# Start-up credits for the flow-control semaphores of the bidirectional GRU scan kernel, with the matching wait values on all engines

A Trainium2 kernel in raw Bass, reviewed for correctness before it was run.

## The reference

~~~python
import numpy as np
import jax
import jax.numpy as jnp
def _softmax(x, axis=-1):
    return jax.nn.softmax(x, axis=axis)
def _gelu(x):
    return jax.nn.gelu(x, approximate=True)
def _silu(x):
    return jax.nn.silu(x)
def _sigmoid(x):
    return jax.nn.sigmoid(x)
def _layernorm(x, axis=-1, eps=1e-5):
    m = jnp.mean(x, axis=axis, keepdims=True)
    v = jnp.var(x, axis=axis, keepdims=True)
    return (x - m) / jnp.sqrt(v + eps)
def _scatter_add(tgt, idx, src, axis=0):
    return tgt.at[idx].add(src)
def _segment_sum(src, seg, n):
    return jax.ops.segment_sum(src, seg, n)
kernel_name = 'mk_conv_preact_d1_conv_nchw192_ee3bb5'
def setup_inputs(seed: int = 0):
    np.random.seed(seed)
    _w = jnp.asarray
    def _rec_inputs():
        import jax
        import jax.numpy as jnp
        _gk = jax.random.key(seed)
        x = -0.0002221 + 1 * jax.random.normal(jax.random.fold_in(_gk, 1), (8, 192, 128, 128), jnp.float32)
        return x
    x = _rec_inputs()
    def _L0_conv_setup():
        import jax, jax.numpy as jnp
        import numpy as np
        B, C, H, W, D = (8, 192, 128, 128, 64)
        def _gru_scan(seq, W_ih, W_hh, b_ih, b_hh):
            N, T, Dh = (seq.shape[0], seq.shape[1], W_hh.shape[1])
            x_gates = jnp.einsum('ntd,gd->ntg', seq, W_ih) + b_ih
            h0 = jnp.zeros((N, Dh), seq.dtype)
            def step(h, xg):
                hg = h @ W_hh.T + b_hh
                xr, xz, xn = jnp.split(xg, 3, axis=-1)
                hr, hz, hn = jnp.split(hg, 3, axis=-1)
                r = jax.nn.sigmoid(xr + hr)
                z = jax.nn.sigmoid(xz + hz)
                n = jnp.tanh(xn + r * hn)
                h_new = (1.0 - z) * n + z * h
                return (h_new, h_new)
            _, hs = jax.lax.scan(step, h0, jnp.swapaxes(x_gates, 0, 1))
            return jnp.swapaxes(hs, 0, 1)
        def _scan_direction(x, Wi, bi, W_ih, W_hh, b_ih, b_hh, Wo, bo, transpose, reverse):
            b, c, h, w = x.shape
            xs = jnp.transpose(x, (0, 3, 2, 1)) if transpose else jnp.transpose(x, (0, 2, 3, 1))
            if reverse:
                xs = xs[:, :, ::-1, :]
            A, T = (xs.shape[1], xs.shape[2])
            seq = xs.reshape(b * A, T, c) @ Wi.T + bi
            hs = _gru_scan(seq, W_ih, W_hh, b_ih, b_hh)
            out = hs @ Wo.T + bo
            out = out.reshape(b, A, T, c)
            if reverse:
                out = out[:, :, ::-1, :]
            return jnp.transpose(out, (0, 3, 2, 1)) if transpose else jnp.transpose(out, (0, 3, 1, 2))
        key = jax.random.key(seed)
        ks = jax.random.split(key, 9)
        s = 0.1
        return {'x': jax.random.normal(ks[0], (B, C, H, W), jnp.float32), 'Wi': jax.random.normal(ks[1], (D, C), jnp.float32) * s, 'bi': jax.random.normal(ks[2], (D,), jnp.float32) * s, 'W_ih': jax.random.normal(ks[3], (3 * D, D), jnp.float32) * s, 'W_hh': jax.random.normal(ks[4], (3 * D, D), jnp.float32) * s, 'b_ih': jax.random.normal(ks[5], (3 * D,), jnp.float32) * s, 'b_hh': jax.random.normal(ks[6], (3 * D,), jnp.float32) * s, 'Wo': jax.random.normal(ks[7], (C, D), jnp.float32) * s, 'bo': jax.random.normal(ks[8], (C,), jnp.float32) * s}
    _L0_conv_all = _L0_conv_setup()
    _L0_conv_in = {k: v for k, v in _L0_conv_all.items() if k in ('Wi', 'bi', 'W_ih', 'W_hh', 'b_ih', 'b_hh', 'Wo', 'bo', )}
    del _L0_conv_all
    return {
        "x": x,
        "L0_conv_Wi": _L0_conv_in["Wi"],
        "L0_conv_bi": _L0_conv_in["bi"],
        "L0_conv_W_ih": _L0_conv_in["W_ih"],
        "L0_conv_W_hh": _L0_conv_in["W_hh"],
        "L0_conv_b_ih": _L0_conv_in["b_ih"],
        "L0_conv_b_hh": _L0_conv_in["b_hh"],
        "L0_conv_Wo": _L0_conv_in["Wo"],
        "L0_conv_bo": _L0_conv_in["bo"],
    }
def reference(x, L0_conv_Wi, L0_conv_bi, L0_conv_W_ih, L0_conv_W_hh, L0_conv_b_ih, L0_conv_b_hh, L0_conv_Wo, L0_conv_bo):
    import jax
    import jax.numpy as jnp
    def _L0_conv_ref(x, Wi, bi, W_ih, W_hh, b_ih, b_hh, Wo, bo):
        import jax, jax.numpy as jnp
        import numpy as np
        B, C, H, W, D = (8, 192, 128, 128, 64)
        def _gru_scan(seq, W_ih, W_hh, b_ih, b_hh):
            N, T, Dh = (seq.shape[0], seq.shape[1], W_hh.shape[1])
            x_gates = jnp.einsum('ntd,gd->ntg', seq, W_ih) + b_ih
            h0 = jnp.zeros((N, Dh), seq.dtype)
            def step(h, xg):
                hg = h @ W_hh.T + b_hh
                xr, xz, xn = jnp.split(xg, 3, axis=-1)
                hr, hz, hn = jnp.split(hg, 3, axis=-1)
                r = jax.nn.sigmoid(xr + hr)
                z = jax.nn.sigmoid(xz + hz)
                n = jnp.tanh(xn + r * hn)
                h_new = (1.0 - z) * n + z * h
                return (h_new, h_new)
            _, hs = jax.lax.scan(step, h0, jnp.swapaxes(x_gates, 0, 1))
            return jnp.swapaxes(hs, 0, 1)
        def _scan_direction(x, Wi, bi, W_ih, W_hh, b_ih, b_hh, Wo, bo, transpose, reverse):
            b, c, h, w = x.shape
            xs = jnp.transpose(x, (0, 3, 2, 1)) if transpose else jnp.transpose(x, (0, 2, 3, 1))
            if reverse:
                xs = xs[:, :, ::-1, :]
            A, T = (xs.shape[1], xs.shape[2])
            seq = xs.reshape(b * A, T, c) @ Wi.T + bi
            hs = _gru_scan(seq, W_ih, W_hh, b_ih, b_hh)
            out = hs @ Wo.T + bo
            out = out.reshape(b, A, T, c)
            if reverse:
                out = out[:, :, ::-1, :]
            return jnp.transpose(out, (0, 3, 2, 1)) if transpose else jnp.transpose(out, (0, 3, 1, 2))
        p = (Wi, bi, W_ih, W_hh, b_ih, b_hh, Wo, bo)
        right = _scan_direction(x, *p, transpose=False, reverse=False)
        down = _scan_direction(x, *p, transpose=True, reverse=False)
        left = _scan_direction(x, *p, transpose=False, reverse=True)
        up = _scan_direction(x, *p, transpose=True, reverse=True)
        return (right + down + left + up) / 4.0
    def _gn(v, G=32, eps=1e-5):
        B_, C_, H_, W_ = v.shape
        g = v.reshape(B_, G, C_ // G, H_, W_)
        m = jnp.mean(g, axis=(2, 3, 4), keepdims=True)
        s = jnp.var(g, axis=(2, 3, 4), keepdims=True)
        return ((g - m) / jnp.sqrt(s + eps)).reshape(v.shape)
    def _ln_c(v, eps=1e-6):
        m = jnp.mean(v, axis=1, keepdims=True)
        s = jnp.var(v, axis=1, keepdims=True)
        return (v - m) / jnp.sqrt(s + eps)
    def _ln_t(v, eps=1e-5):
        m = jnp.mean(v, axis=-1, keepdims=True)
        s = jnp.var(v, axis=-1, keepdims=True)
        return (v - m) / jnp.sqrt(s + eps)
    def _to_tokens(v):
        B_, C_, H_, W_ = v.shape
        return v.reshape(B_, C_, H_ * W_).transpose(0, 2, 1)
    def _from_tokens(t, like):
        B_, C_, H_, W_ = like.shape
        return t.transpose(0, 2, 1).reshape(B_, C_, H_, W_)
    x = x + _L0_conv_ref(_gn(x), L0_conv_Wi, L0_conv_bi, L0_conv_W_ih, L0_conv_W_hh, L0_conv_b_ih, L0_conv_b_hh, L0_conv_Wo, L0_conv_bo)
    return x
_drawn_inputs = setup_inputs
def setup_inputs(seed=0):
    import zlib
    import numpy as np
    out = dict(_drawn_inputs(seed))
    spreads = {}
    factors = {}
    for name, (base, spread) in spreads.items():
        noise = np.random.default_rng([zlib.crc32(name.encode()), seed]).standard_normal(out[name].shape)
        drawn = base * np.exp(spread * noise) if base else spread * noise
        out[name] = jnp.asarray(drawn.astype(out[name].dtype))
    for name, factor in factors.items():
        out[name] = (out[name] * factor).astype(out[name].dtype)
    return out
~~~

## The kernel before

This version passed the check below.

~~~python
import concourse.bass as bass
from concourse import mybir
from contextlib import ExitStack
def gru_scan_2d_kernel(nc: bass.Bass, x, wi_t, bi, w_ih_t, w_hh_t, b_ih, b_hh, wo_t, bo,
                       avg_part, sel_low, sel_high_a, sel_high_b, out):
    fp32 = mybir.dt.float32
    ALU = mybir.AluOpType
    ACT = mybir.ActivationFunctionType
    B, C, HH, WW = x.shape
    D = wi_t.shape[1]
    P = 128
    GROUPS = 32
    EPS = 1e-5
    PX = HH * WW
    PAIRS = B // 2
    T = WW
    N = HH
    N2 = 2 * N
    TILE = 512
    TILES = PX // TILE
    XSLOTS = 4
    OSLOTS = 2
    CLOW = P
    CHIGH = C - CLOW
    SPART = C * PX // P
    CHUNK = 768
    CPI = SPART // CHUNK
    BNF = CHUNK // 2
    NSTAT = 2 * CPI
    UN = 4
    N_WEIGHT_LOADS = 6 + 2 * (5 + 3 * 4)
    assert CPI * UN == T and CHIGH == D == 64 and HH == WW == P
    x_px = x.rearrange("b c h w -> b c (h w)")
    out_px = out.rearrange("b c h w -> b c (h w)")
    x_flat = x.rearrange("b c h w -> b (c h w)").rearrange("b (p m) -> b p m", p=P)
    ctx = ExitStack()
    with ctx:
        def sb(name, shape, dt=fp32):
            return ctx.enter_context(nc.sbuf_tensor(name, shape, dt))
        def sem(name):
            return ctx.enter_context(nc.semaphore(name))
        seq = sb("seq", [P, PX])
        hsum = sb("hsum", [P, PX])
        xt = sb("xt", [P, XSLOTS, 3, TILE])
        ot = sb("ot", [P, OSLOTS, 3, TILE])
        sx = sb("sx", [P, 2, CHUNK])
        bn = sb("bn", [P, 2, NSTAT * 6])
        h = sb("h", [P, 2, 2, N2])
        r = sb("r", [P, 2, N2])
        z = sb("z", [P, 2, N2])
        t1 = sb("t1", [P, 2, N2])
        t2 = sb("t2", [P, 2, N2])
        n = sb("n", [P, 2, N2])
        d = sb("d", [P, 2, N2])
        e = sb("e", [P, 2, N2])
        wi_low = sb("wi_low", [P, D])
        wi_high = sb("wi_high", [P, P])
        wa = sb("wa", [P, D])
        wb = sb("wb", [P, D])
        wc = sb("wc", [P, P])
        wx = sb("wx", [P, 3, P])
        wh = sb("wh", [P, 3, P])
        wo_a = sb("wo_a", [P, P])
        wo_b = sb("wo_b", [P, P])
        wo_c = sb("wo_c", [P, P])
        s_avg = sb("s_avg", [P, P])
        s_low = sb("s_low", [P, P])
        s_ha = sb("s_ha", [P, P])
        s_hb = sb("s_hb", [P, P])
        bih = sb("bih", [P, 3])
        bhh = sb("bhh", [P, 3])
        brz = sb("brz", [P, 2])
        bi2 = sb("bi2", [P, 1])
        bo_low = sb("bo_low", [P, 1])
        bo_high = sb("bo_high", [P, 1])
        mv = sb("mv", [P, 2, 2])
        sm = sb("sm", [P, 12, 3])
        bseq = sb("bseq", [P, 1])
        bank = [ctx.enter_context(nc.psum_tensor(f"bank{i}", [P, TILE], fp32)) for i in range(8)]
        rx_ps = [bank[0], bank[3]]
        hn_ps = [bank[1], bank[4]]
        z_ps = [bank[2], bank[5]]
        fin_ps = [bank[0:3], bank[3:6]]
        proj_ps = bank[6:8]
        stat_ps = bank[6]
        w_loaded = sem("w_loaded")
        w_zeroed = sem("w_zeroed")
        w_ready = sem("w_ready")
        x_loaded = [sem(f"x_loaded{i}") for i in range(XSLOTS)]
        x_finished = sem("x_finished")
        out_stored = [sem(f"out_stored{i}") for i in range(OSLOTS)]
        sx_loaded = [sem(f"sx_loaded{i}") for i in range(2)]
        sx_used = [sem(f"sx_used{i}") for i in range(2)]
        stat_dve = sem("stat_dve")
        stat_pe = sem("stat_pe")
        stat_sd = sem("stat_sd")
        seq_ready = sem("seq_ready")
        proj_ready = sem("proj_ready")
        fin_ready = sem("fin_ready")
        pre_r = [sem(f"pre_r{c}") for c in range(2)]
        pre_n = [sem(f"pre_n{c}") for c in range(2)]
        pre_z = [sem(f"pre_z{c}") for c in range(2)]
        r_ready = [sem(f"r_ready{c}") for c in range(2)]
        z_ready = [sem(f"z_ready{c}") for c in range(2)]
        t1_ready = [sem(f"t1_ready{c}") for c in range(2)]
        t2_ready = [sem(f"t2_ready{c}") for c in range(2)]
        n_ready = [sem(f"n_ready{c}") for c in range(2)]
        d_ready = [sem(f"d_ready{c}") for c in range(2)]
        e_ready = [sem(f"e_ready{c}") for c in range(2)]
        h_ready = [sem(f"h_ready{c}") for c in range(2)]
        h_added = [sem(f"h_added{c}") for c in range(2)]
        hsum_zeroed = sem("hsum_zeroed")
        H1 = T + 1
        NSD = 17
        NSP = 3
        seq_hw = seq[:, :].rearrange("p (h w) -> p h w", w=WW)
        hsum_hw = hsum[:, :].rearrange("p (h w) -> p h w", w=WW)
        def pixels(view, c, back, t):
            s = (T - 1) - t if back else t
            if c == 0:
                return view[:, :, bass.ds(s, 1)].rearrange("p h w -> p (h w)")
            return view[:, bass.ds(s, 1), :].rearrange("p h w -> p (h w)")
        block = ctx.enter_context(nc.Block())
        @block.sync
        def _(sp):
            loads = [(wi_low[:, :], wi_t[0:CLOW, :]), (s_avg[:, :], avg_part), (s_low[:, :], sel_low),
                     (s_ha[:, :], sel_high_a), (s_hb[:, :], sel_high_b)]
            bo_col = bo.rearrange("(c o) -> c o", o=1)
            bi_col = bi.rearrange("(c o) -> c o", o=1)
            loads.append((bo_low[:, :], bo_col[0:CLOW, :]))
            sp.wait_ge(w_zeroed, 1)
            for k in range(2):
                half = slice(k * D, (k + 1) * D)
                loads += [(wi_high[half, half], wi_t[CLOW:C, :]),
                          (wo_c[half, half], wo_t[:, CLOW:C]),
                          ((wo_a, wo_b)[k][half, :], wo_t[:, 0:CLOW]),
                          (bi2[half, :], bi_col),
                          (bo_high[half, :], bo_col[CLOW:C, :])]
                for g in range(3):
                    loads += [(wx[half, g, half], w_ih_t[:, g * D:(g + 1) * D]),
                              (wh[half, g, half], w_hh_t[:, g * D:(g + 1) * D]),
                              (bih[half, g:g + 1], b_ih.rearrange("(c o) -> c o", o=1)[g * D:(g + 1) * D, :]),
                              (bhh[half, g:g + 1], b_hh.rearrange("(c o) -> c o", o=1)[g * D:(g + 1) * D, :])]
            assert len(loads) == N_WEIGHT_LOADS
            for dst, src in loads:
                sp.dma_start(dst, src).then_inc(w_loaded, 16)
            def load_stats(pair):
                with sp.Fori(0, CPI) as i:
                    for a in range(2):
                        sp.wait_ge(sx_used[a], CPI * pair + i)
                        src = x_flat[bass.ds(2 * pair + a, 1), :, bass.ds(i * CHUNK, CHUNK)]
                        sp.dma_start(sx[:, a, :], src.rearrange("b p m -> (b p) m")).then_inc(sx_loaded[a], 16)
            def load_x(pair, i, s):
                img = 2 * pair
                px = bass.ds((i + s) * TILE, TILE)
                def src(k, lo, hi):
                    return x_px[bass.ds(img + k, 1), lo:hi, px].rearrange("b c n -> (b c) n")
                sp.dma_start(xt[:, s, 0, :], src(0, 0, CLOW)).then_inc(x_loaded[s], 16)
                sp.dma_start(xt[:, s, 1, :], src(1, 0, CLOW)).then_inc(x_loaded[s], 16)
                sp.dma_start(xt[0:D, s, 2, :], src(0, CLOW, C)).then_inc(x_loaded[s], 16)
                sp.dma_start(xt[D:P, s, 2, :], src(1, CLOW, C)).then_inc(x_loaded[s], 16)
            def pair_loads(g, stats):
                for s in range(XSLOTS):
                    sp.wait_ge(x_finished, TILES * g + s + 1)
                    load_x(g, 0, s)
                with sp.Fori(1, TILES // XSLOTS) as j:
                    i = j * XSLOTS
                    for s in range(XSLOTS):
                        sp.wait_ge(proj_ready, TILES * g + i + s - XSLOTS + 1)
                        load_x(g, i, s)
                if stats:
                    load_stats(g + 1)
                for s in range(XSLOTS):
                    sp.wait_ge(proj_ready, TILES * g + TILES - XSLOTS + s + 1)
                    load_x(g, 0, s)
                with sp.Fori(1, TILES // XSLOTS) as j:
                    i = j * XSLOTS
                    for s in range(XSLOTS):
                        sp.wait_ge(x_finished, TILES * g + i + s + 1)
                        load_x(g, i, s)
            load_stats(0)
            with sp.Fori(0, PAIRS - 1) as g:
                pair_loads(g, True)
            pair_loads(PAIRS - 1, False)
        @block.gpsimd
        def _(pool):
            for w in (wi_high, wo_a, wo_b, wo_c, wx):
                pool.memset(w[:], 0.0)
            pool.memset(wh[:], 0.0).then_inc(w_zeroed, 1)
            with pool.Fori(0, PAIRS) as g:
                with pool.Fori(0, T // 2) as j:
                    t0 = j * 2
                    pool.wait_ge(hsum_zeroed, g + 1)
                    for u in range(2):
                        for c in range(2):
                            pool.wait_ge(h_ready[c], H1 * g + t0 + u + 2)
                            pool.wait_ge(h_added[1 - c], 1 + T * g + t0 + u + c)
                            for back in range(2):
                                px = pixels(hsum_hw, c, back, t0 + u)
                                ins = pool.tensor_tensor(px, px, h[:, c, (u + 1) % 2, back * N:(back + 1) * N],
                                                         ALU.add)
                            ins.then_inc(h_added[c], 1)
        @block.scalar
        def _(act):
            with act.Fori(0, PAIRS) as g:
                act.wait_ge(stat_dve, NSD * g + 6)
                act.activation(sm[:, 1, :], sm[:, 0, :], ACT.Sqrt).then_inc(stat_sd, 1)
                act.wait_ge(stat_dve, NSD * g + NSD)
                with act.Fori(0, TILES // 2) as j:
                    i = j * 2
                    for s in range(2):
                        act.wait_ge(proj_ready, TILES * g + i + s + 1)
                        act.activation(seq[:, bass.ds((i + s) * TILE, TILE)], proj_ps[s][:, :], ACT.Identity,
                                       bias=bseq[:, 0:1]).then_inc(seq_ready, 1)
                with act.Fori(0, T) as t:
                    for c in range(2):
                        act.wait_ge(pre_r[c], T * g + t + 1)
                        act.activation(r[:, c, :], rx_ps[c][:, 0:N2], ACT.Sigmoid, bias=brz[:, 0:1])\
                           .then_inc(r_ready[c], 1)
                        act.wait_ge(pre_z[c], T * g + t + 1)
                        act.activation(z[:, c, :], z_ps[c][:, 0:N2], ACT.Sigmoid, bias=brz[:, 1:2])\
                           .then_inc(z_ready[c], 1)
                        act.wait_ge(t2_ready[c], T * g + t + 1)
                        act.activation(n[:, c, :], t2[:, c, :], ACT.Tanh, bias=bih[:, 2:3])\
                           .then_inc(n_ready[c], 1)
                def store(i, s):
                    act.wait_ge(x_finished, XSLOTS + TILES * g + i + s + 1)
                    px = bass.ds((i + s) * TILE, TILE)
                    def dst(k, lo, hi):
                        return out_px[bass.ds(2 * g + k, 1), lo:hi, px].rearrange("b c n -> (b c) n")
                    act.dma_start(dst(0, 0, CLOW), ot[:, s, 0, :]).then_inc(out_stored[s], 16)
                    act.dma_start(dst(1, 0, CLOW), ot[:, s, 1, :]).then_inc(out_stored[s], 16)
                    act.dma_start(dst(0, CLOW, C), ot[0:D, s, 2, :]).then_inc(out_stored[s], 16)
                    act.dma_start(dst(1, CLOW, C), ot[D:P, s, 2, :]).then_inc(out_stored[s], 16)
                with act.Fori(0, TILES // OSLOTS) as j:
                    i = j * OSLOTS
                    for s in range(OSLOTS):
                        store(i, s)
            for s in range(OSLOTS):
                act.wait_ge(out_stored[s], 64 * (PAIRS * TILES // OSLOTS))
        @block.tensor
        def _(pe):
            pe.wait_ge(w_loaded, 16 * N_WEIGHT_LOADS)
            pe.wait_ge(w_ready, 5)
            with pe.Fori(0, PAIRS) as g:
                pe.wait_ge(stat_dve, NSD * g + 2)
                pe.matmul(stat_ps[:, 0:2], s_avg[:, :], mv[:, :, 0], start=True, stop=True).then_inc(stat_pe, 1)
                pe.wait_ge(stat_dve, NSD * g + 5)
                pe.matmul(stat_ps[:, 8:10], s_low[:, :], mv[:, 0, :], start=True, stop=True)
                pe.matmul(stat_ps[:, 10:12], s_low[:, :], mv[:, 1, :], start=True, stop=True)
                pe.matmul(stat_ps[:, 12:14], s_ha[:, :], mv[:, 0, :], start=True, stop=False)
                pe.matmul(stat_ps[:, 12:14], s_hb[:, :], mv[:, 1, :], start=False, stop=True).then_inc(stat_pe, 1)
                pe.wait_ge(stat_dve, NSD * g + 13)
                pe.matmul(stat_ps[:, 16:17], wi_high[:, :], sm[:, 8, 2:3], start=True, stop=False,
                          skip_group_check=True)
                pe.matmul(stat_ps[0:D, 16:17], wi_low[:, :], sm[:, 8, 0:1], start=False, stop=True,
                          skip_group_check=True)
                pe.matmul(stat_ps[D:P, 16:17], wi_low[:, :], sm[:, 8, 1:2], start=False, stop=True,
                          skip_group_check=True).then_inc(stat_pe, 1)
                with pe.Fori(0, TILES // XSLOTS) as j:
                    i = j * XSLOTS
                    pe.wait_ge(stat_dve, NSD * g + NSD)
                    pe.wait_ge(x_finished, XSLOTS + TILES * g)
                    for s in range(XSLOTS):
                        pe.wait_ge(x_loaded[s], 64 * (2 * (TILES // XSLOTS) * g + 1) + 16 * i)
                        pe.wait_ge(seq_ready, TILES * g + i + s + 1)
                        ps = proj_ps[s % 2]
                        pe.matmul(ps[:, :], wc[:, :], xt[:, s, 2, :], start=True, stop=False, skip_group_check=True)
                        pe.matmul(ps[0:D, :], wa[:, :], xt[:, s, 0, :], start=False, stop=True,
                                  skip_group_check=True)
                        pe.matmul(ps[D:P, :], wb[:, :], xt[:, s, 1, :], start=False, stop=True,
                                  skip_group_check=True).then_inc(proj_ready, 1)
                with pe.Fori(0, T // 2) as j:
                    t0 = j * 2
                    pe.wait_ge(seq_ready, 2 + TILES * (g + 1))
                    for u in range(2):
                        t = t0 + u
                        for c in range(2):
                            rx, hn, zz = rx_ps[c], hn_ps[c], z_ps[c]
                            def x_part(ps, col, gate, start):
                                for back in range(2):
                                    pe.matmul(ps[:, col + back * N:col + (back + 1) * N], wx[:, gate, :],
                                              pixels(seq_hw, c, back, t), start=start and back == 0, stop=False,
                                              skip_group_check=True)
                            pe.wait_ge(z_ready[c], T * g + t)
                            x_part(zz, 0, 1, True)
                            pe.wait_ge(t2_ready[c], T * g + t)
                            x_part(rx, 0, 0, True)
                            x_part(rx, N2, 2, False)
                            pe.wait_ge(h_ready[c], H1 * g + t + 1)
                            hc = h[:, c, u, :]
                            pe.matmul(rx[:, 0:N2], wh[:, 0, :], hc, start=False, stop=True,
                                      skip_group_check=True).then_inc(pre_r[c], 1)
                            pe.matmul(hn[:, 0:N2], wh[:, 2, :], hc, start=True, stop=True,
                                      skip_group_check=True).then_inc(pre_n[c], 1)
                            pe.matmul(zz[:, 0:N2], wh[:, 1, :], hc, start=False, stop=True,
                                      skip_group_check=True).then_inc(pre_z[c], 1)
                with pe.Fori(0, TILES // 2) as j:
                    i = j * 2
                    for c in range(2):
                        pe.wait_ge(h_added[c], 1 + T * (g + 1))
                    for s in range(2):
                        pe.wait_ge(x_finished, XSLOTS - 1 + TILES * g + i + s)
                        hs = hsum[:, bass.ds((i + s) * TILE, TILE)]
                        pe.matmul(fin_ps[s][0][:, :], wo_a[:, :], hs, start=True, stop=True)
                        pe.matmul(fin_ps[s][1][:, :], wo_b[:, :], hs, start=True, stop=True)
                        pe.matmul(fin_ps[s][2][:, :], wo_c[:, :], hs, start=True, stop=True).then_inc(fin_ready, 1)
        @block.vector
        def _(dve):
            dve.memset(sm[:, 9, 0:1], 0.0).then_inc(x_finished, XSLOTS)
            dve.memset(h[:, 0, 0, :], 0.0).then_inc(h_added[0], 1)
            dve.memset(h[:, 1, 0, :], 0.0).then_inc(h_added[1], 1)
            dve.memset(sm[:, 9, 2:3], 0.0).then_inc(seq_ready, 2)
            dve.wait_ge(w_loaded, 16 * N_WEIGHT_LOADS)
            dve.tensor_tensor(brz[:, :], bih[:, 0:2], bhh[:, 0:2], ALU.add).then_inc(w_ready, 1)
            dve.tensor_scalar(wo_a[:, :], wo_a[:, :], 0.25, None, ALU.mult).then_inc(w_ready, 1)
            dve.tensor_scalar(wo_b[:, :], wo_b[:, :], 0.25, None, ALU.mult).then_inc(w_ready, 1)
            dve.tensor_scalar(wo_c[:, :], wo_c[:, :], 0.25, None, ALU.mult).then_inc(w_ready, 1)
            dve.memset(sm[:, 10, 0:1], 0.0).then_inc(w_ready, 1)
            def chunk_stats(pair, i, a):
                dve.wait_ge(sx_loaded[a], 16 * (CPI * pair + i + 1))
                for k in range(2):
                    ins = dve.bn_stats(bn[:, a, :].rearrange("p (s k) -> p s k", k=12)[:, bass.ds(i, 1), 6 * k:6 * k + 6]
                                       .rearrange("p s k -> p (s k)"), sx[:, a, k * BNF:(k + 1) * BNF])
                ins.then_inc(sx_used[a], 1)
            def scan(g, stats):
                with dve.Fori(0, T // UN) as i:
                    for u in range(UN):
                        t = UN * i + u
                        for c in range(2):
                            old, new = h[:, c, u % 2, :], h[:, c, (u + 1) % 2, :]
                            k = T * g + t + 1
                            dve.wait_ge(pre_n[c], k)
                            dve.wait_ge(r_ready[c], k)
                            dve.scalar_tensor_tensor(out=t1[:, c, :], in0=hn_ps[c][:, 0:N2],
                                                     scalar=bhh[:, 2:3], in1=r[:, c, :], op0=ALU.add,
                                                     op1=ALU.mult).then_inc(t1_ready[c], 1)
                            dve.wait_ge(t1_ready[c], k)
                            dve.tensor_tensor(t2[:, c, :], rx_ps[c][:, N2:2 * N2], t1[:, c, :], ALU.add)\
                               .then_inc(t2_ready[c], 1)
                            if stats and u == 1:
                                chunk_stats(g + 1, i, c)
                            dve.wait_ge(n_ready[c], k)
                            dve.tensor_tensor(d[:, c, :], old, n[:, c, :], ALU.subtract).then_inc(d_ready[c], 1)
                            dve.wait_ge(z_ready[c], k)
                            dve.wait_ge(d_ready[c], k)
                            dve.tensor_tensor(e[:, c, :], z[:, c, :], d[:, c, :], ALU.mult).then_inc(e_ready[c], 1)
                            dve.wait_ge(e_ready[c], k)
                            dve.wait_ge(h_added[c], T * g + t)
                            dve.tensor_tensor(new, n[:, c, :], e[:, c, :], ALU.add).then_inc(h_ready[c], 1)
            def stat_chain(g):
                base = NSD * g
                def done(k):
                    dve.wait_ge(stat_dve, base + k)
                for c in range(2):
                    dve.wait_ge(h_added[c], 1 + T * g)
                    dve.wait_ge(sx_used[c], CPI * (g + 1))
                    dve.memset(h[:, c, 0, :], 0.0).then_inc(h_ready[c], 1)
                for a in range(2):
                    dve.bn_aggr(mv[:, a, :], bn[:, a, :]).then_inc(stat_dve, 1)
                done(2)
                dve.wait_ge(stat_pe, NSP * g + 1)
                dve.tensor_tensor(sm[:, 2, 0:2], mv[:, :, 0], stat_ps[:, 0:2], ALU.subtract).then_inc(stat_dve, 1)
                done(3)
                dve.tensor_tensor(sm[:, 3, 0:2], sm[:, 2, 0:2], sm[:, 2, 0:2], ALU.mult).then_inc(stat_dve, 1)
                done(4)
                dve.tensor_tensor(mv[:, :, 1], mv[:, :, 1], sm[:, 3, 0:2], ALU.add).then_inc(stat_dve, 1)
                dve.wait_ge(stat_pe, NSP * g + 2)
                chan = stat_ps[:, 8:14].rearrange("p (i k) -> p i k", k=2)
                dve.tensor_scalar(sm[:, 0, :], chan[:, :, 1], EPS, None, ALU.add).then_inc(stat_dve, 1)
                dve.tensor_copy(sm[:, 4, :], chan[:, :, 0]).then_inc(stat_dve, 1)
                dve.wait_ge(stat_sd, g + 1)
                dve.reciprocal(sm[:, 5, :], sm[:, 1, :]).then_inc(stat_dve, 1)
                done(8)
                dve.tensor_tensor(sm[:, 6, :], sm[:, 5, :], sm[:, 5, :], ALU.mult).then_inc(stat_dve, 1)
                done(9)
                dve.tensor_tensor(sm[:, 7, :], sm[:, 6, :], sm[:, 0, :], ALU.mult).then_inc(stat_dve, 1)
                done(10)
                dve.tensor_scalar(sm[:, 10, :], sm[:, 7, :], -0.5, 1.5, ALU.mult, ALU.add).then_inc(stat_dve, 1)
                done(11)
                dve.tensor_tensor(sm[:, 11, :], sm[:, 5, :], sm[:, 10, :], ALU.mult).then_inc(stat_dve, 1)
                done(12)
                dve.scalar_tensor_tensor(out=sm[:, 8, :], in0=sm[:, 4, :], scalar=-1.0, in1=sm[:, 11, :],
                                         op0=ALU.mult, op1=ALU.mult).then_inc(stat_dve, 1)
                dve.tensor_scalar(wa[:, :], wi_low[:, :], sm[:, 11, 0:1], None, ALU.mult).then_inc(stat_dve, 1)
                dve.tensor_scalar(wb[:, :], wi_low[:, :], sm[:, 11, 1:2], None, ALU.mult).then_inc(stat_dve, 1)
                dve.tensor_scalar(wc[:, :], wi_high[:, :], sm[:, 11, 2:3], None, ALU.mult).then_inc(stat_dve, 1)
                dve.wait_ge(stat_pe, NSP * g + 3)
                dve.tensor_tensor(bseq[:, :], stat_ps[:, 16:17], bi2[:, :], ALU.add).then_inc(stat_dve, 1)
                dve.wait_ge(fin_ready, TILES * g)
                dve.memset(hsum[:, :], 0.0).then_inc(hsum_zeroed, 1)
            def finish(g):
                with dve.Fori(0, TILES // XSLOTS) as j:
                    i = j * XSLOTS
                    for s in range(XSLOTS):
                        o = s % OSLOTS
                        dve.wait_ge(x_loaded[s], 64 * ((2 * g + 1) * (TILES // XSLOTS) + 1) + 16 * i)
                        if s < OSLOTS:
                            dve.wait_ge(out_stored[o], 64 * (TILES // OSLOTS) * g + 32 * i)
                        else:
                            dve.wait_ge(out_stored[o], 64 * (TILES // OSLOTS) * g + 32 * i + 64)
                        dve.wait_ge(fin_ready, TILES * g + i + s + 1)
                        for k in range(3):
                            ins = dve.scalar_tensor_tensor(
                                out=ot[:, o, k, :], in0=fin_ps[s % 2][k][:, :],
                                scalar=(bo_low if k < 2 else bo_high)[:, 0:1], in1=xt[:, s, k, :],
                                op0=ALU.add, op1=ALU.add)
                        ins.then_inc(x_finished, 1)
            with dve.Fori(0, CPI) as i:
                for a in range(2):
                    chunk_stats(0, i, a)
            with dve.Fori(0, PAIRS - 1) as g:
                stat_chain(g)
                scan(g, True)
                finish(g)
            stat_chain(PAIRS - 1)
            scan(PAIRS - 1, False)
            finish(PAIRS - 1)
def kernel(x, L0_conv_Wi, L0_conv_bi, L0_conv_W_ih, L0_conv_W_hh, L0_conv_b_ih, L0_conv_b_hh, L0_conv_Wo, L0_conv_bo):
    import numpy as np
    import concourse.bacc as bacc
    from concourse.bass_utils import run_bass_kernel_spmd
    part = np.arange(128) // 4
    chan = np.arange(192) // 6
    share = np.float32(0.25)
    avg_part = (part[:, None] == part[None, :]).astype(np.float32) * share
    sel = (part[:, None] == chan[None, :]).astype(np.float32) * share
    sel_high_a = np.zeros((128, 128), np.float32)
    sel_high_b = np.zeros((128, 128), np.float32)
    sel_high_a[:, 0:64] = sel[:, 128:192]
    sel_high_b[:, 64:128] = sel[:, 128:192]
    arrays = {
        "x": np.ascontiguousarray(x),
        "wi_t": np.ascontiguousarray(np.asarray(L0_conv_Wi).T),
        "bi": np.ascontiguousarray(L0_conv_bi),
        "w_ih_t": np.ascontiguousarray(np.asarray(L0_conv_W_ih).T),
        "w_hh_t": np.ascontiguousarray(np.asarray(L0_conv_W_hh).T),
        "b_ih": np.ascontiguousarray(L0_conv_b_ih),
        "b_hh": np.ascontiguousarray(L0_conv_b_hh),
        "wo_t": np.ascontiguousarray(np.asarray(L0_conv_Wo).T),
        "bo": np.ascontiguousarray(L0_conv_bo),
        "avg_part": avg_part,
        "sel_low": np.ascontiguousarray(sel[:, 0:128]),
        "sel_high_a": sel_high_a,
        "sel_high_b": sel_high_b,
    }
    nc = bacc.Bacc("TRN2", target_bir_lowering=False, num_devices=1)
    args = [nc.dram_tensor(name, a.shape, mybir.dt.from_np(a.dtype), kind="ExternalInput").ap()
            for name, a in arrays.items()]
    out = nc.dram_tensor("out", arrays["x"].shape, mybir.dt.float32, kind="ExternalOutput").ap()
    gru_scan_2d_kernel(nc, *args, out)
    return run_bass_kernel_spmd(nc, [arrays], core_ids=[0]).results[0]["out"]
~~~

## The change

The change gives every credit-style semaphore an initial token, posted by a short loop of Vector memsets, so that the first wait on each buffer is met by a real increment and not by the value zero. Waits on `z_ready`, `t2_ready`, `sx_used`, `fin_ready` and `out_stored` rise by the size of their token: one, or 64 for the store semaphores. The start-up memsets of `h` go away, because `stat_chain` already clears `h[:, c, 0, :]` for every pair. The arithmetic and data flow stay the same.

~~~diff
--- before.py
+++ after.py
@@ -146,9 +146,9 @@
                 sp.dma_start(dst, src).then_inc(w_loaded, 16)
             def load_stats(pair):
                 with sp.Fori(0, CPI) as i:
                     for a in range(2):
-                        sp.wait_ge(sx_used[a], CPI * pair + i)
+                        sp.wait_ge(sx_used[a], 1 + CPI * pair + i)
                         src = x_flat[bass.ds(2 * pair + a, 1), :, bass.ds(i * CHUNK, CHUNK)]
                         sp.dma_start(sx[:, a, :], src.rearrange("b p m -> (b p) m")).then_inc(sx_loaded[a], 16)
             def load_x(pair, i, s):
                 img = 2 * pair
@@ -219,9 +219,9 @@
                            .then_inc(r_ready[c], 1)
                         act.wait_ge(pre_z[c], T * g + t + 1)
                         act.activation(z[:, c, :], z_ps[c][:, 0:N2], ACT.Sigmoid, bias=brz[:, 1:2])\
                            .then_inc(z_ready[c], 1)
-                        act.wait_ge(t2_ready[c], T * g + t + 1)
+                        act.wait_ge(t2_ready[c], 1 + T * g + t + 1)
                         act.activation(n[:, c, :], t2[:, c, :], ACT.Tanh, bias=bih[:, 2:3])\
                            .then_inc(n_ready[c], 1)
                 def store(i, s):
                     act.wait_ge(x_finished, XSLOTS + TILES * g + i + s + 1)
@@ -236,9 +236,9 @@
                     i = j * OSLOTS
                     for s in range(OSLOTS):
                         store(i, s)
             for s in range(OSLOTS):
-                act.wait_ge(out_stored[s], 64 * (PAIRS * TILES // OSLOTS))
+                act.wait_ge(out_stored[s], 64 * (PAIRS * TILES // OSLOTS + 1))
         @block.tensor
         def _(pe):
             pe.wait_ge(w_loaded, 16 * N_WEIGHT_LOADS)
             pe.wait_ge(w_ready, 5)
@@ -281,11 +281,11 @@
                                 for back in range(2):
                                     pe.matmul(ps[:, col + back * N:col + (back + 1) * N], wx[:, gate, :],
                                               pixels(seq_hw, c, back, t), start=start and back == 0, stop=False,
                                               skip_group_check=True)
-                            pe.wait_ge(z_ready[c], T * g + t)
+                            pe.wait_ge(z_ready[c], 1 + T * g + t)
                             x_part(zz, 0, 1, True)
-                            pe.wait_ge(t2_ready[c], T * g + t)
+                            pe.wait_ge(t2_ready[c], 1 + T * g + t)
                             x_part(rx, 0, 0, True)
                             x_part(rx, N2, 2, False)
                             pe.wait_ge(h_ready[c], H1 * g + t + 1)
                             hc = h[:, c, u, :]
@@ -306,12 +306,13 @@
                         pe.matmul(fin_ps[s][1][:, :], wo_b[:, :], hs, start=True, stop=True)
                         pe.matmul(fin_ps[s][2][:, :], wo_c[:, :], hs, start=True, stop=True).then_inc(fin_ready, 1)
         @block.vector
         def _(dve):
-            dve.memset(sm[:, 9, 0:1], 0.0).then_inc(x_finished, XSLOTS)
-            dve.memset(h[:, 0, 0, :], 0.0).then_inc(h_added[0], 1)
-            dve.memset(h[:, 1, 0, :], 0.0).then_inc(h_added[1], 1)
-            dve.memset(sm[:, 9, 2:3], 0.0).then_inc(seq_ready, 2)
+            tokens = [(x_finished, XSLOTS), (seq_ready, 2), (fin_ready, 1)] + [(o, 64) for o in out_stored]
+            for c in range(2):
+                tokens += [(s, 1) for s in (h_added[c], z_ready[c], t2_ready[c], sx_used[c])]
+            for token, count in tokens:
+                dve.memset(sm[:, 9, 0:1], 0.0).then_inc(token, count)
             dve.wait_ge(w_loaded, 16 * N_WEIGHT_LOADS)
             dve.tensor_tensor(brz[:, :], bih[:, 0:2], bhh[:, 0:2], ALU.add).then_inc(w_ready, 1)
             dve.tensor_scalar(wo_a[:, :], wo_a[:, :], 0.25, None, ALU.mult).then_inc(w_ready, 1)
             dve.tensor_scalar(wo_b[:, :], wo_b[:, :], 0.25, None, ALU.mult).then_inc(w_ready, 1)
@@ -341,9 +342,9 @@
                             if stats and u == 1:
                                 chunk_stats(g + 1, i, c)
                             dve.wait_ge(n_ready[c], k)
                             dve.tensor_tensor(d[:, c, :], old, n[:, c, :], ALU.subtract).then_inc(d_ready[c], 1)
-                            dve.wait_ge(z_ready[c], k)
+                            dve.wait_ge(z_ready[c], k + 1)
                             dve.wait_ge(d_ready[c], k)
                             dve.tensor_tensor(e[:, c, :], z[:, c, :], d[:, c, :], ALU.mult).then_inc(e_ready[c], 1)
                             dve.wait_ge(e_ready[c], k)
                             dve.wait_ge(h_added[c], T * g + t)
@@ -353,9 +354,9 @@
                 def done(k):
                     dve.wait_ge(stat_dve, base + k)
                 for c in range(2):
                     dve.wait_ge(h_added[c], 1 + T * g)
-                    dve.wait_ge(sx_used[c], CPI * (g + 1))
+                    dve.wait_ge(sx_used[c], 1 + CPI * (g + 1))
                     dve.memset(h[:, c, 0, :], 0.0).then_inc(h_ready[c], 1)
                 for a in range(2):
                     dve.bn_aggr(mv[:, a, :], bn[:, a, :]).then_inc(stat_dve, 1)
                 done(2)
@@ -386,21 +387,21 @@
                 dve.tensor_scalar(wb[:, :], wi_low[:, :], sm[:, 11, 1:2], None, ALU.mult).then_inc(stat_dve, 1)
                 dve.tensor_scalar(wc[:, :], wi_high[:, :], sm[:, 11, 2:3], None, ALU.mult).then_inc(stat_dve, 1)
                 dve.wait_ge(stat_pe, NSP * g + 3)
                 dve.tensor_tensor(bseq[:, :], stat_ps[:, 16:17], bi2[:, :], ALU.add).then_inc(stat_dve, 1)
-                dve.wait_ge(fin_ready, TILES * g)
+                dve.wait_ge(fin_ready, 1 + TILES * g)
                 dve.memset(hsum[:, :], 0.0).then_inc(hsum_zeroed, 1)
             def finish(g):
                 with dve.Fori(0, TILES // XSLOTS) as j:
                     i = j * XSLOTS
                     for s in range(XSLOTS):
                         o = s % OSLOTS
                         dve.wait_ge(x_loaded[s], 64 * ((2 * g + 1) * (TILES // XSLOTS) + 1) + 16 * i)
                         if s < OSLOTS:
-                            dve.wait_ge(out_stored[o], 64 * (TILES // OSLOTS) * g + 32 * i)
+                            dve.wait_ge(out_stored[o], 64 * ((TILES // OSLOTS) * g + 1) + 32 * i)
                         else:
-                            dve.wait_ge(out_stored[o], 64 * (TILES // OSLOTS) * g + 32 * i + 64)
-                        dve.wait_ge(fin_ready, TILES * g + i + s + 1)
+                            dve.wait_ge(out_stored[o], 64 * ((TILES // OSLOTS) * g + 2) + 32 * i)
+                        dve.wait_ge(fin_ready, 1 + TILES * g + i + s + 1)
                         for k in range(3):
                             ins = dve.scalar_tensor_tensor(
                                 out=ot[:, o, k, :], in0=fin_ps[s % 2][k][:, :],
                                 scalar=(bo_low if k < 2 else bo_high)[:, 0:1], in1=xt[:, s, k, :],
~~~

## The check

The check is the build for the chip, then a run in the instruction-level simulator with its race detector on. The run must end, and the outputs must be finite and agree with the reference within bounds. The ways it can end:

A. it passes
B. a data race: two accesses to the same memory (SBUF, PSUM or DRAM) that nothing orders, a PSUM bank conflict among them
C. a semaphore race: a wait that different increments can meet, or an increment or clear that is not ordered with a wait and can change what the wait sees
D. deadlock or hang: instructions wait on each other for ever, whether the build finds the cycle, the simulator stops, or the run times out
E. NaN or inf turns up in an output or on the way
F. wrong values: finite, but they differ from the reference by more than the check allows
G. a read of memory that was never written or still holds another tile's data, or an access out of bounds
H. the build refuses the kernel: no space, an operand or instruction that the hardware rules do not allow, or a check of the builder such as low-precision accumulation
I. the chip stops the program with an error

## The review, before the run

Constants: PAIRS=4, TILES=32, T=128, CPI=32, XSLOTS=4, OSLOTS=2, H1=129. Tokens come first in the Vector stream with no wait before them, so they cannot block.

**Counts, semaphore by semaphore.**
- `sx_used[a]`: token 1, then one increment per `chunk_stats`. SP waits `1 + CPI * pair + i`, so the first load needs only the token and load i needs i earlier chunks consumed. `stat_chain` waits `1 + CPI * (g + 1)`, which is all 32 chunks of pair g. Both waiters moved.
- `z_ready[c]`: token, then one ACT increment per step. PE waits `1 + T * g + t` and Vector waits `k + 1` = T*g+t+2. Both equal the largest value reachable at that point, since the next z needs a new `h_ready`.
- `t2_ready[c]`: Vector is the only producer. ACT waits `1 + T * g + t + 1`, and PE waits `1 + T * g + t` before it overwrites `rx`. Both are right.
- `fin_ready`: token 1, then 32 per pair from PE. The waits are `1 + TILES * g` before the `hsum` memset and `1 + TILES * g + i + s + 1` in `finish`. Both moved, and there is no other waiter.
- `out_stored[o]`: token 64, then four DMAs of 16 per tile. Before tile i+s of pair g, slot o has seen 16g + i/2 stores (one more when s≥2). That gives 64*(16g+1)+32i and 64*(16g+2)+32i, as written. The final wait is 64*(64+1)=4160, and 64 stores plus the token make 4160.
- `h_added`, `x_finished` and `seq_ready` keep their start values 1, 4 and 2, so their unchanged waits still fit.

**Are tokens ordered before other producers?** ACT's first `z_ready` increment follows `pre_z`, which PE posts after its wait for the token. PE's first `fin_ready` increment follows `hsum_zeroed`, through Pool and `h_added`, and Vector posts that after `wait_ge(fin_ready, 1)`. The first store follows `x_finished` ≥ 5, which Vector posts after waiting `out_stored` ≥ 64. Pool's first `h_added` increments follow `h_ready`, and `stat_chain` waits for the token before posting that. No wait can be met by an unintended increment.

**Mixed DMA and compute increments on `out_stored`.** The Trainium skill's DMA page advises a dedicated semaphore that is zero at its first DMA use. Here it holds 64. Every wait asks for the full sum of all increments issued so far, so partial DMA counts cannot pass it. An increment of 64 is larger than any compute increment used before, although 4 on `x_finished` already passed.

**Removed `h` memsets.** `dve.memset(h[:, c, 0, :], 0.0).then_inc(h_ready[c], 1)` runs in each `stat_chain`, before PE can pass `H1 * g + t + 1`. Slot 1 is written at step 0 before it is read. No uninitialised read appears.

**The place that deserves the least trust.** All 13 tokens write the same cell: `dve.memset(sm[:, 9, 0:1], 0.0).then_inc(token, count)`, with no wait between them. The old tokens used separate cells. This is write after write on one engine, all writing zero, and nothing reads row 9. The Trainium skill's VectorE page shows stale data only for same-engine read after write. The old kernel already relies on in-order completion on Vector: the first `bn_stats` of a chunk is covered by the second one's increment. PE also rewrites the same PSUM columns in accumulation with no semaphore. No line of the old kernel proves that the detector accepts unsynchronised same-engine SBUF rewrites on Vector, so a report here is the main risk.

**Other checks.** PSUM bank reuse still rests, among others, on `t2_ready` and `z_ready`, each shifted consistently, and on `x_finished`, which is unchanged. Register expressions have forms already used, such as `1 + T * g + ...` and `64 * (...) + 16 * i`. SBUF, PSUM and the number of semaphores are unchanged. The arithmetic is untouched.

Chances: A 0.64, B 0.22, C 0.05, D 0.03, E 0.01, F 0.01, G 0.01, H 0.02, I 0.01.

Forecast: A

## The result

The version failed with a data race.

~~~text
RaceCondition: Single-core race (core 0)
WRITE(sm) without proper synchronization with prior op WRITE(sm) which is DVE instruction #1, but this WRITE is only synchronized with DVE instructions through #0.
Prior Instruction I-1326 : DVE Memset out=[dt.float32@sm_set+27:[[36, 128], [1, 1]]] mode=Const constant=0  update:S[x_finished]+=4
Current Instruction I-1327 : DVE Memset out=[dt.float32@sm_set+27:[[36, 128], [1, 1]]] mode=Const constant=0  update:S[seq_ready]+=2
~~~

## The repair

A later version passed the same check. Against the failing version:

~~~diff
--- before.py
+++ after.py
@@ -76,6 +76,7 @@
         mv = sb("mv", [P, 2, 2])
         sm = sb("sm", [P, 12, 3])
         bseq = sb("bseq", [P, 1])
+        spare = sb("spare", [P, 16])
         bank = [ctx.enter_context(nc.psum_tensor(f"bank{i}", [P, TILE], fp32)) for i in range(8)]
         rx_ps = [bank[0], bank[3]]
         hn_ps = [bank[1], bank[4]]
@@ -241,7 +242,7 @@
         @block.tensor
         def _(pe):
             pe.wait_ge(w_loaded, 16 * N_WEIGHT_LOADS)
-            pe.wait_ge(w_ready, 5)
+            pe.wait_ge(w_ready, 4)
             with pe.Fori(0, PAIRS) as g:
                 pe.wait_ge(stat_dve, NSD * g + 2)
                 pe.matmul(stat_ps[:, 0:2], s_avg[:, :], mv[:, :, 0], start=True, stop=True).then_inc(stat_pe, 1)
@@ -310,14 +311,13 @@
             tokens = [(x_finished, XSLOTS), (seq_ready, 2), (fin_ready, 1)] + [(o, 64) for o in out_stored]
             for c in range(2):
                 tokens += [(s, 1) for s in (h_added[c], z_ready[c], t2_ready[c], sx_used[c])]
-            for token, count in tokens:
-                dve.memset(sm[:, 9, 0:1], 0.0).then_inc(token, count)
+            for k, (token, count) in enumerate(tokens):
+                dve.memset(spare[:, k:k + 1], 0.0).then_inc(token, count)
             dve.wait_ge(w_loaded, 16 * N_WEIGHT_LOADS)
             dve.tensor_tensor(brz[:, :], bih[:, 0:2], bhh[:, 0:2], ALU.add).then_inc(w_ready, 1)
             dve.tensor_scalar(wo_a[:, :], wo_a[:, :], 0.25, None, ALU.mult).then_inc(w_ready, 1)
             dve.tensor_scalar(wo_b[:, :], wo_b[:, :], 0.25, None, ALU.mult).then_inc(w_ready, 1)
             dve.tensor_scalar(wo_c[:, :], wo_c[:, :], 0.25, None, ALU.mult).then_inc(w_ready, 1)
-            dve.memset(sm[:, 10, 0:1], 0.0).then_inc(w_ready, 1)
             def chunk_stats(pair, i, a):
                 dve.wait_ge(sx_loaded[a], 16 * (CPI * pair + i + 1))
                 for k in range(2):
~~~

## Which parts matter

Each of these was run through the same check:

- only the part of the repair at lines 79 to 79 (from `bank = [ctx.enter_context(nc.psum_tensor(f"bank{i}", [P, TILE], fp32))`) of the failing version: failed with a data race, as before
- only the part of the repair at lines 244 to 244 (from `pe.wait_ge(w_ready, 5)`) of the failing version: failed with a data race, as before
- only the part of the repair at lines 320 to 320 (from `dve.memset(sm[:, 10, 0:1], 0.0).then_inc(w_ready, 1)`) of the failing version: failed with a data race, as before
- the repair without its part at lines 244 to 244 (from `pe.wait_ge(w_ready, 5)`) of the failing version: deadlocked ("DeadlockException: Deadlock detected! / simulate(): machine quiescent with 7 timeline(s) still parked — deadlock: /   core 0 I-1063: parked on SemWait { wait: SyncWait { sync_type: semaphore, id: 102, ant_name: Some("w_ready"), wait_mode: sem_ge_imm, wait_value: Some(5), wait_reg: None }, receive_overhead_ns: 12 }")
- the repair without its part at lines 313 to 314 (from `for token, count in tokens:`) of the failing version: failed with a data race, as before
- the repair without its part at lines 320 to 320 (from `dve.memset(sm[:, 10, 0:1], 0.0).then_inc(w_ready, 1)`) of the failing version: passed the check

## Why

The fault is in the start-up loop on the Vector engine. It builds a list of 13 tokens and posts each with `dve.memset(sm[:, 9, 0:1], 0.0).then_inc(token, count)`. The destination does not depend on the loop, so all 13 memsets write the same column of `sm`. No `wait_ge` stands between them.

The message fits this exactly. `sm` has shape `[P, 12, 3]`, so a row is 36 elements and `sm[:, 9, 0:1]` starts at 9*3 = 27. The tool prints `sm_set+27:[[36, 128], [1, 1]]` for both instructions. The first two list entries are `(x_finished, XSLOTS)` and `(seq_ready, 2)`. The message names them as `update:S[x_finished]+=4` and `update:S[seq_ready]+=2`, so these are trips 0 and 1 of the loop.

The second write is "only synchronized with DVE instructions through #0", while the first write is instruction #1. Nothing had made Vector wait for its own earlier memset. The detector does not take issue order on Vector as ordering between two writes to SBUF. It stopped at the first such pair. The later memsets write the same column, but the message does not reach them.

The version before the change did not have this overlap. Its start-up memsets went to `sm[:, 9, 0:1]`, `h[:, 0, 0, :]`, `h[:, 1, 0, :]` and `sm[:, 9, 2:3]`, all different addresses. Folding them into one loop made them share one.

Two parts of the repair remove the fault: the new tile `spare = sb("spare", [P, 16])` and the loop that writes `spare[:, k:k + 1]`. With 13 tokens and 16 columns, every memset has its own column, so no two writes need ordering. The runs agree. The tile alone still races, and the repair without the loop part still races. The loop part alone was not run, and it could not stand without the tile it names.

The other two parts concern `w_ready` and have nothing to do with the race. Each alone leaves the race in place. Deleting the fifth increment, `dve.memset(sm[:, 10, 0:1], 0.0).then_inc(w_ready, 1)`, is not needed, because the repair without that deletion passed. Lowering the wait to `pe.wait_ge(w_ready, 4)` is only the companion of that deletion. In code order the waiter is Tensor's first use of `w_ready`, before its pair loop. The remaining producers are the four Vector scale and add instructions after `dve.wait_ge(w_loaded, ...)`. With the deletion and a wait of 5, four increments never reach five, and that run deadlocked with `w_ready` as the named wait. The smallest repair the evidence suggests is the tile and the loop, with `w_ready` left as it was; that combination was not run.

The repair takes away the overlap itself, so it does more than hide it from the check. It adds no ordering, and none is needed, since every memset has its own column. The passing run also supports the shifted wait values, because the repair leaves the other tokens and thresholds alone.

No run puts a wait between the memsets, though rewrites with a wait between them, as of `t1[:, c, :]`, passed. The evidence does not show why repeated matmul writes to one PSUM bank in program order are accepted.

## On a chip

From the reported race no harm is to be expected: all 13 memsets write zero to one column of `sm` row 9, and no instruction in the code reads that row, so the order in which they land cannot change a result. This rests on the code; no chip run is shown. A separate point is open in the repaired version too: `out_stored` holds 64 before its first DMA, while the Trainium skill's DMA page asks that a DMA semaphore be 0 at its first DMA use.

## The review in hindsight

The review named the cause but chose another letter. It called the shared memset cell "the place that deserves the least trust", gave the reason ("write after write on one engine"), and put 0.22 on B against 0.64 on A.

The step that went wrong is the use made of "The old kernel already relies on in-order completion on Vector: the first `bn_stats` of a chunk is covered by the second one's increment." That case has a waiter: SP waits on `sx_used` before it overwrites the chunk, and the two `bn_stats` write different columns of `bn`. It shows that one increment can cover earlier instructions once somebody waits. It does not show that two writes with no wait between them are ordered. The matmul comparison is drawn from another engine and from PSUM accumulation.

The old code pointed the other way. Its start-up memsets all had different destinations. Where Vector wrote a cell again, as with `t1[:, c, :]`, a wait such as `dve.wait_ge(t1_ready[c], k)` lay in between. With no example of an unordered rewrite that passed, B deserved the larger chance.

The review's counts for the shifted waits were sound: the passing version keeps those thresholds.

## What to carry to other kernels

When several instructions exist only to post semaphore increments, check that each writes its own scratch cell or that a wait that covers the earlier one, or an explicit drain, separates them. Here the race detector reported two unordered writes to one SBUF address on the Vector engine even though both write the same value and nobody reads it. When an increment is deleted, lower every wait that counted it, or the waiter may park for ever. To argue that this check will accept same-engine order, look for a passing line with the same engine, the same memory and no wait, not for a similar one; such a line speaks for the check and does not show that a chip is safe.
